# Cross-interaction tower kernel: the final per-tile sums redistributed between GpSimd and the Vector engine, with new semaphores for the handover

A Trainium2 kernel in raw Bass, reviewed for correctness before it was run.

## The reference

~~~python
import numpy as np
import jax
import jax.numpy as jnp
def _softmax(x, axis=-1):
    return jax.nn.softmax(x, axis=axis)
def _gelu(x):
    return jax.nn.gelu(x, approximate=True)
def _silu(x):
    return jax.nn.silu(x)
def _sigmoid(x):
    return jax.nn.sigmoid(x)
def _layernorm(x, axis=-1, eps=1e-05):
    m = jnp.mean(x, axis=axis, keepdims=True)
    v = jnp.var(x, axis=axis, keepdims=True)
    return (x - m) / jnp.sqrt(v + eps)
def _scatter_add(tgt, idx, src, axis=0):
    return tgt.at[idx].add(src)
def _segment_sum(src, seg, n):
    return jax.ops.segment_sum(src, seg, n)
kernel_name = 'mk_dlrm_tower_d1_rec_r8_de64e1'
def setup_inputs(seed: int=0):
    np.random.seed(seed)
    _w = jnp.asarray
    def _rec_inputs():
        import jax
        import jax.numpy as jnp
        _tk = jax.random.key(seed)
        dense_ctx = jax.random.normal(jax.random.fold_in(_tk, 190), (512, 16), jnp.float32)
        ids = jnp.stack([jax.random.randint(jax.random.fold_in(_tk, 200 + f), (512,), 0, v, jnp.int32) for f, v in enumerate([125000, 1250, 1250, 1000, 1250, 1250, 1000, 1250, 12500, 1250, 1250, 1000, 1000, 1250, 125000, 12500, 125000, 125000, 1000, 125000, 12500, 1000, 12500, 1000, 125000, 1250, 125000, 12500, 12500, 1000, 1250, 12500, 12500, 125000, 1250, 12500, 12500, 1250, 1000])], axis=1)
        tbl_0 = 0.05 * jax.random.normal(jax.random.fold_in(_tk, 500 + 0), (125000, 16), jnp.float32)
        tbl_1 = 0.05 * jax.random.normal(jax.random.fold_in(_tk, 500 + 1), (1250, 16), jnp.float32)
        tbl_2 = 0.05 * jax.random.normal(jax.random.fold_in(_tk, 500 + 2), (1250, 16), jnp.float32)
        tbl_3 = 0.05 * jax.random.normal(jax.random.fold_in(_tk, 500 + 3), (1000, 16), jnp.float32)
        tbl_4 = 0.05 * jax.random.normal(jax.random.fold_in(_tk, 500 + 4), (1250, 16), jnp.float32)
        tbl_5 = 0.05 * jax.random.normal(jax.random.fold_in(_tk, 500 + 5), (1250, 16), jnp.float32)
        tbl_6 = 0.05 * jax.random.normal(jax.random.fold_in(_tk, 500 + 6), (1000, 16), jnp.float32)
        tbl_7 = 0.05 * jax.random.normal(jax.random.fold_in(_tk, 500 + 7), (1250, 16), jnp.float32)
        tbl_8 = 0.05 * jax.random.normal(jax.random.fold_in(_tk, 500 + 8), (12500, 16), jnp.float32)
        tbl_9 = 0.05 * jax.random.normal(jax.random.fold_in(_tk, 500 + 9), (1250, 16), jnp.float32)
        tbl_10 = 0.05 * jax.random.normal(jax.random.fold_in(_tk, 500 + 10), (1250, 16), jnp.float32)
        tbl_11 = 0.05 * jax.random.normal(jax.random.fold_in(_tk, 500 + 11), (1000, 16), jnp.float32)
        tbl_12 = 0.05 * jax.random.normal(jax.random.fold_in(_tk, 500 + 12), (1000, 16), jnp.float32)
        tbl_13 = 0.05 * jax.random.normal(jax.random.fold_in(_tk, 500 + 13), (1250, 16), jnp.float32)
        tbl_14 = 0.05 * jax.random.normal(jax.random.fold_in(_tk, 500 + 14), (125000, 16), jnp.float32)
        tbl_15 = 0.05 * jax.random.normal(jax.random.fold_in(_tk, 500 + 15), (12500, 16), jnp.float32)
        tbl_16 = 0.05 * jax.random.normal(jax.random.fold_in(_tk, 500 + 16), (125000, 16), jnp.float32)
        tbl_17 = 0.05 * jax.random.normal(jax.random.fold_in(_tk, 500 + 17), (125000, 16), jnp.float32)
        tbl_18 = 0.05 * jax.random.normal(jax.random.fold_in(_tk, 500 + 18), (1000, 16), jnp.float32)
        tbl_19 = 0.05 * jax.random.normal(jax.random.fold_in(_tk, 500 + 19), (125000, 16), jnp.float32)
        tbl_20 = 0.05 * jax.random.normal(jax.random.fold_in(_tk, 500 + 20), (12500, 16), jnp.float32)
        tbl_21 = 0.05 * jax.random.normal(jax.random.fold_in(_tk, 500 + 21), (1000, 16), jnp.float32)
        tbl_22 = 0.05 * jax.random.normal(jax.random.fold_in(_tk, 500 + 22), (12500, 16), jnp.float32)
        tbl_23 = 0.05 * jax.random.normal(jax.random.fold_in(_tk, 500 + 23), (1000, 16), jnp.float32)
        tbl_24 = 0.05 * jax.random.normal(jax.random.fold_in(_tk, 500 + 24), (125000, 16), jnp.float32)
        tbl_25 = 0.05 * jax.random.normal(jax.random.fold_in(_tk, 500 + 25), (1250, 16), jnp.float32)
        tbl_26 = 0.05 * jax.random.normal(jax.random.fold_in(_tk, 500 + 26), (125000, 16), jnp.float32)
        tbl_27 = 0.05 * jax.random.normal(jax.random.fold_in(_tk, 500 + 27), (12500, 16), jnp.float32)
        tbl_28 = 0.05 * jax.random.normal(jax.random.fold_in(_tk, 500 + 28), (12500, 16), jnp.float32)
        tbl_29 = 0.05 * jax.random.normal(jax.random.fold_in(_tk, 500 + 29), (1000, 16), jnp.float32)
        tbl_30 = 0.05 * jax.random.normal(jax.random.fold_in(_tk, 500 + 30), (1250, 16), jnp.float32)
        tbl_31 = 0.05 * jax.random.normal(jax.random.fold_in(_tk, 500 + 31), (12500, 16), jnp.float32)
        tbl_32 = 0.05 * jax.random.normal(jax.random.fold_in(_tk, 500 + 32), (12500, 16), jnp.float32)
        tbl_33 = 0.05 * jax.random.normal(jax.random.fold_in(_tk, 500 + 33), (125000, 16), jnp.float32)
        tbl_34 = 0.05 * jax.random.normal(jax.random.fold_in(_tk, 500 + 34), (1250, 16), jnp.float32)
        tbl_35 = 0.05 * jax.random.normal(jax.random.fold_in(_tk, 500 + 35), (12500, 16), jnp.float32)
        tbl_36 = 0.05 * jax.random.normal(jax.random.fold_in(_tk, 500 + 36), (12500, 16), jnp.float32)
        tbl_37 = 0.05 * jax.random.normal(jax.random.fold_in(_tk, 500 + 37), (1250, 16), jnp.float32)
        tbl_38 = 0.05 * jax.random.normal(jax.random.fold_in(_tk, 500 + 38), (1000, 16), jnp.float32)
        _rk = jax.random.fold_in(_tk, 7)
        W_top1 = 0.05 * jax.random.normal(jax.random.fold_in(_tk, 801), (400, 512), jnp.float32)
        W_top2 = 0.0441942 * jax.random.normal(jax.random.fold_in(_tk, 802), (512, 256), jnp.float32)
        W_top3 = 0.0625 * jax.random.normal(jax.random.fold_in(_tk, 803), (256, 1), jnp.float32)
        b_top1 = jnp.zeros((512,), jnp.float32)
        b_top2 = jnp.zeros((256,), jnp.float32)
        return (dense_ctx, ids, tbl_0, tbl_1, tbl_2, tbl_3, tbl_4, tbl_5, tbl_6, tbl_7, tbl_8, tbl_9, tbl_10, tbl_11, tbl_12, tbl_13, tbl_14, tbl_15, tbl_16, tbl_17, tbl_18, tbl_19, tbl_20, tbl_21, tbl_22, tbl_23, tbl_24, tbl_25, tbl_26, tbl_27, tbl_28, tbl_29, tbl_30, tbl_31, tbl_32, tbl_33, tbl_34, tbl_35, tbl_36, tbl_37, tbl_38, W_top1, b_top1, W_top2, b_top2, W_top3)
    dense_ctx, ids, tbl_0, tbl_1, tbl_2, tbl_3, tbl_4, tbl_5, tbl_6, tbl_7, tbl_8, tbl_9, tbl_10, tbl_11, tbl_12, tbl_13, tbl_14, tbl_15, tbl_16, tbl_17, tbl_18, tbl_19, tbl_20, tbl_21, tbl_22, tbl_23, tbl_24, tbl_25, tbl_26, tbl_27, tbl_28, tbl_29, tbl_30, tbl_31, tbl_32, tbl_33, tbl_34, tbl_35, tbl_36, tbl_37, tbl_38, W_top1, b_top1, W_top2, b_top2, W_top3 = _rec_inputs()
    def _L0_rec_setup():
        import jax, jax.numpy as jnp
        import numpy as np
        B, F0, D = (256, 39, 16)
        CROSS = [128, 128, 128]
        key = jax.random.key(seed)
        k0, k1, k2, k3 = jax.random.split(key, 4)
        inputs = jax.random.normal(k0, (B, F0, D), dtype=jnp.float32)
        f0 = jax.random.normal(k1, (F0 * F0, CROSS[0]), dtype=jnp.float32) * 0.05
        f1 = jax.random.normal(k2, (CROSS[0] * F0, CROSS[1]), dtype=jnp.float32) * 0.05
        f2 = jax.random.normal(k3, (CROSS[1] * F0, CROSS[2]), dtype=jnp.float32) * 0.05
        return {'inputs': inputs, 'f0': f0, 'f1': f1, 'f2': f2}
    _L0_rec_all = _L0_rec_setup()
    _L0_rec_in = {k: v for k, v in _L0_rec_all.items() if k in ('f0', 'f1', 'f2')}
    del _L0_rec_all
    return {'dense_ctx': dense_ctx, 'ids': ids, 'tbl_0': tbl_0, 'tbl_1': tbl_1, 'tbl_2': tbl_2, 'tbl_3': tbl_3, 'tbl_4': tbl_4, 'tbl_5': tbl_5, 'tbl_6': tbl_6, 'tbl_7': tbl_7, 'tbl_8': tbl_8, 'tbl_9': tbl_9, 'tbl_10': tbl_10, 'tbl_11': tbl_11, 'tbl_12': tbl_12, 'tbl_13': tbl_13, 'tbl_14': tbl_14, 'tbl_15': tbl_15, 'tbl_16': tbl_16, 'tbl_17': tbl_17, 'tbl_18': tbl_18, 'tbl_19': tbl_19, 'tbl_20': tbl_20, 'tbl_21': tbl_21, 'tbl_22': tbl_22, 'tbl_23': tbl_23, 'tbl_24': tbl_24, 'tbl_25': tbl_25, 'tbl_26': tbl_26, 'tbl_27': tbl_27, 'tbl_28': tbl_28, 'tbl_29': tbl_29, 'tbl_30': tbl_30, 'tbl_31': tbl_31, 'tbl_32': tbl_32, 'tbl_33': tbl_33, 'tbl_34': tbl_34, 'tbl_35': tbl_35, 'tbl_36': tbl_36, 'tbl_37': tbl_37, 'tbl_38': tbl_38, 'W_top1': W_top1, 'b_top1': b_top1, 'W_top2': W_top2, 'b_top2': b_top2, 'W_top3': W_top3, 'L0_rec_f0': _L0_rec_in['f0'], 'L0_rec_f1': _L0_rec_in['f1'], 'L0_rec_f2': _L0_rec_in['f2']}
def reference(dense_ctx, ids, tbl_0, tbl_1, tbl_2, tbl_3, tbl_4, tbl_5, tbl_6, tbl_7, tbl_8, tbl_9, tbl_10, tbl_11, tbl_12, tbl_13, tbl_14, tbl_15, tbl_16, tbl_17, tbl_18, tbl_19, tbl_20, tbl_21, tbl_22, tbl_23, tbl_24, tbl_25, tbl_26, tbl_27, tbl_28, tbl_29, tbl_30, tbl_31, tbl_32, tbl_33, tbl_34, tbl_35, tbl_36, tbl_37, tbl_38, W_top1, b_top1, W_top2, b_top2, W_top3, L0_rec_f0, L0_rec_f1, L0_rec_f2):
    import jax
    import jax.numpy as jnp
    def _L0_rec_ref(inputs, f0, f1, f2):
        import jax, jax.numpy as jnp
        import numpy as np
        B, F0, D = (256, 39, 16)
        CROSS = [128, 128, 128]
        filters = [f0, f1, f2]
        x0 = inputs
        xk = inputs
        outs = []
        for W in filters:
            b, f, d = x0.shape
            g = xk.shape[1]
            z = jnp.einsum('bfd,bgd->bfgd', x0, xk).reshape(b, f * g, d)
            cur = jnp.einsum('bpd,pm->bmd', z, W)
            outs.append(cur)
            xk = cur
        result = jnp.concatenate(outs, axis=1)
        return jnp.sum(result, axis=-1)
    e = jnp.stack([tbl_0[ids[:, 0]], tbl_1[ids[:, 1]], tbl_2[ids[:, 2]], tbl_3[ids[:, 3]], tbl_4[ids[:, 4]], tbl_5[ids[:, 5]], tbl_6[ids[:, 6]], tbl_7[ids[:, 7]], tbl_8[ids[:, 8]], tbl_9[ids[:, 9]], tbl_10[ids[:, 10]], tbl_11[ids[:, 11]], tbl_12[ids[:, 12]], tbl_13[ids[:, 13]], tbl_14[ids[:, 14]], tbl_15[ids[:, 15]], tbl_16[ids[:, 16]], tbl_17[ids[:, 17]], tbl_18[ids[:, 18]], tbl_19[ids[:, 19]], tbl_20[ids[:, 20]], tbl_21[ids[:, 21]], tbl_22[ids[:, 22]], tbl_23[ids[:, 23]], tbl_24[ids[:, 24]], tbl_25[ids[:, 25]], tbl_26[ids[:, 26]], tbl_27[ids[:, 27]], tbl_28[ids[:, 28]], tbl_29[ids[:, 29]], tbl_30[ids[:, 30]], tbl_31[ids[:, 31]], tbl_32[ids[:, 32]], tbl_33[ids[:, 33]], tbl_34[ids[:, 34]], tbl_35[ids[:, 35]], tbl_36[ids[:, 36]], tbl_37[ids[:, 37]], tbl_38[ids[:, 38]]], axis=1)
    z = _L0_rec_ref(e, L0_rec_f0, L0_rec_f1, L0_rec_f2)
    z = z.reshape(z.shape[0], -1)
    h = jnp.concatenate([z, dense_ctx], axis=1)
    h = jnp.maximum(h @ W_top1 + b_top1, 0.0)
    h = jnp.maximum(h @ W_top2 + b_top2, 0.0)
    y = h @ W_top3
    return y
_drawn_inputs = setup_inputs
def setup_inputs(seed=0):
    import zlib
    import numpy as np
    out = dict(_drawn_inputs(seed))
    spreads = {'b_top1': (0.0, 0.613), 'b_top2': (0.0, 0.283)}
    factors = {'tbl_0': 4.765,
     'tbl_1': 4.903,
     'tbl_2': 4.496,
     'tbl_3': 4.794,
     'tbl_4': 4.988,
     'tbl_5': 4.911,
     'tbl_6': 4.6,
     'tbl_7': 4.852,
     'tbl_8': 5.236,
     'tbl_9': 4.488,
     'tbl_10': 5.269,
     'tbl_11': 4.776,
     'tbl_12': 4.494,
     'tbl_13': 4.474,
     'tbl_14': 4.574,
     'tbl_15': 4.706,
     'tbl_16': 5.181,
     'tbl_17': 4.683,
     'tbl_18': 5.015,
     'tbl_19': 4.791,
     'tbl_20': 4.872,
     'tbl_21': 4.899,
     'tbl_22': 4.822,
     'tbl_23': 4.729,
     'tbl_24': 4.702,
     'tbl_25': 4.448,
     'tbl_26': 4.964,
     'tbl_27': 5.022,
     'tbl_28': 4.622,
     'tbl_29': 4.382,
     'tbl_30': 4.942,
     'tbl_31': 4.407,
     'tbl_32': 4.793,
     'tbl_33': 4.623,
     'tbl_34': 4.855,
     'tbl_35': 4.643,
     'tbl_36': 4.867,
     'tbl_37': 4.99,
     'tbl_38': 5.136,
     'L0_rec_f1': 5.127,
     'L0_rec_f2': 8.0}
    for name, (base, spread) in spreads.items():
        noise = np.random.default_rng([zlib.crc32(name.encode()), seed]).standard_normal(out[name].shape)
        drawn = base * np.exp(spread * noise) if base else spread * noise
        out[name] = jnp.asarray(drawn.astype(out[name].dtype))
    for name, factor in factors.items():
        out[name] = (out[name] * factor).astype(out[name].dtype)
    return out
~~~

## The kernel before

This version passed the check below.

~~~python
from contextlib import ExitStack
import concourse.bass as bass
from concourse import mybir
B, F, D, M = 512, 39, 16, 128
FP = F + 1
TILE = 128
TB = TILE // D
TPC = 4
CHUNK = TPC * TILE
CB = CHUNK // D
GS = 3
GPC = -(-CB // GS)
EARLY = 6
GATHERS_AT = [range(6, 9), range(9, GPC), range(0, 3), range(3, 6)]
GROWS = GS * F
FULL = CB - (GS - 1) * GPC
NCH = B // CB
NT = NCH * TPC
SHIFTS = F // 2 + 1
SPT = 3
ZT = -(-SHIFTS // SPT)
ZROWS = [F * min(SPT, SHIFTS - SPT * t) for t in range(ZT)]
ZMAX = max(ZROWS)
NZ = 4
FG = 4
GROUPS = [list(range(f, min(f + FG, F))) for f in range(0, F, FG)]
NG = len(GROUPS)
OWNER = "DADADADADD"
DF = sum(len(g) for g, o in zip(GROUPS, OWNER) if o == "D")
AG = OWNER.count("A")
A_WIDTH = [len(g) * M for g, o in zip(GROUPS, OWNER) if o == "A"]
NY = 5
H1, H2 = 512, 256
KD = 16
LOADS = ZT + 1
PAIRS_AT = {(0, 0): 0, (0, 4): 1, (0, 6): 2, (0, 9): 3, (1, 4): 4, (1, 6): 5, (1, 9): 6}
WEIGH_AT = {(0, 6): 0, (0, 9): 1, (1, 2): 2, (1, 5): 3, (1, 9): 4, (2, 2): 5, (2, 5): 6}
TURN_AT = (2, 1)
def before(owner, g):
    mine = [GROUPS[i] for i in range(g) if OWNER[i] == owner]
    return len(mine), sum(len(x) for x in mine)
def tower_kernel(nc, args, out):
    fp32, f32r, i32 = mybir.dt.float32, mybir.dt.float32r, mybir.dt.int32
    ALU, ACT, AX = mybir.AluOpType, mybir.ActivationFunctionType, mybir.AxisListType
    ctx = ExitStack()
    with ctx:
        def sb(name, shape, dt=fp32):
            return ctx.enter_context(nc.sbuf_tensor(name, shape, dt))
        def ps(name, cols=512):
            return ctx.enter_context(nc.psum_tensor(name, [128, cols], fp32))
        def sem(name):
            return ctx.enter_context(nc.semaphore(name))
        ident = sb("ident", [128, 128])
        mask = sb("mask", [128, TB])
        base = sb("base", [GROWS, 1], i32)
        w0 = sb("w0", [ZMAX, ZT, M])
        w1h = sb("w1h", [128, F * M], f32r)
        w1l = sb("w1l", [128, F * M], f32r)
        w2 = sb("w2", [128, F, M])
        bias1 = sb("bias1", [128, H1 // 128])
        bias2 = sb("bias2", [128, H2 // 128])
        wt3 = sb("wt3", [128, H2 // 128])
        dense = sb("dense", [KD, B])
        ids_all = sb("ids_all", [GROWS, NCH, GPC], i32)
        rows_all = sb("rows_all", [GROWS, NCH, GPC], i32)
        rows_now = sb("rows_now", [GROWS, GPC], i32)
        emb = sb("emb", [GROWS, GPC, D])
        x0t = sb("x0t", [128, TPC, F])
        spread = sb("spread", [ZMAX, CHUNK])
        rot = sb("rot", [128, ZT, CHUNK])
        pairs = sb("pairs", [128, NZ, CHUNK])
        x1h = sb("x1h", [128, CHUNK], f32r)
        x1l = sb("x1l", [128, CHUNK], f32r)
        accd = sb("accd", [128, 2, 2, M])
        prod = sb("prod", [128, 2, AG, FG * M])
        sum4 = sb("sum4", [128, FG * M])
        sum2 = sb("sum2", [128, 2 * M])
        sum1 = sb("sum1", [128, 3, M])
        x2 = sb("x2", [128, 2, M])
        diag = sb("diag", [128, TPC, TB, FP])
        G = sb("G", [128, FP, B])
        out0 = sb("out0", [128, B])
        flat = G[:, :, :].rearrange("p f b -> p (f b)")
        w1raw = flat[:, 0:F * M]
        w0a = flat[0:ZMAX, F * M:F * M + ZT * M]
        w0b = flat[0:ZMAX, F * M + ZT * M:F * M + 2 * ZT * M]
        h1 = [rot[:, m, :] for m in range(H1 // 128)]
        wt1 = prod[:, :, :, :].rearrange("p a g n -> p (a g n)")[:, 0:4 * H1].rearrange("p (k n) -> p k n", k=4)
        wt2 = pairs[:, 0:2, :].rearrange("p a (k n) -> p (a k) n", n=H2)
        h2 = [pairs[:, 2 + m, :] for m in range(H2 // 128)]
        out2 = sum4
        y = spread[0:1, :]
        Y = [ps(f"Y{i}") for i in range(NY)]
        X1 = ps("X1")
        MISC = ps("MISC")
        XTB = ps("XTB")
        XT = XTB[:, 0:TPC * F].rearrange("p (k f) -> p k f", k=TPC)
        H2P = [Y[4], XTB]
        scratch_t = nc.dram_tensor("x0_scratch", (2 * F, CHUNK), fp32)
        scratch = scratch_t.ap()
        ids_in = sem("ids_in")
        const_in = sem("const_in")
        w0_in = sem("w0_in")
        w1_in = [sem(f"w1_in{i}") for i in range(2)]
        w2_in = sem("w2_in")
        mlp_in = sem("mlp_in")
        rows_ready = sem("rows_ready")
        rows_set = sem("rows_set")
        emb_in = sem("emb_in")
        scratch_in = sem("scratch_in")
        rot_in = sem("rot_in")
        w0_ready = sem("w0_ready")
        w1h_ready = sem("w1h_ready")
        w1l_ready = sem("w1l_ready")
        diag_clear = sem("diag_clear")
        pairs_ready = sem("pairs_ready")
        pairs_used = sem("pairs_used")
        xt_done = sem("xt_done")
        xt_ready = sem("xt_ready")
        diag_ready = sem("diag_ready")
        x1h_ready = sem("x1h_ready")
        x1l_ready = sem("x1l_ready")
        out0_ready = sem("out0_ready")
        y_done = sem("y_done")
        acc_step = sem("acc_step")
        prod_ready = sem("prod_ready")
        pool_step = sem("pool_step")
        g_done = sem("g_done")
        g_stored = sem("g_stored")
        out2_done = sem("out2_done")
        out2_ready = sem("out2_ready")
        h1_done = sem("h1_done")
        h1_act = sem("h1_act")
        h1_dve = sem("h1_dve")
        h2_done = sem("h2_done")
        h2_act = sem("h2_act")
        h2_dve = sem("h2_dve")
        y_sum = sem("y_sum")
        y_ready = sem("y_ready")
        stored = sem("stored")
        POOL_STEPS = AG + 3
        CONST_DMAS, MLP_DMAS = 2, 7
        def x2_count(t):
            return POOL_STEPS * t + POOL_STEPS
        def chunks(eng, body):
            body(0, first=True)
            with eng.Fori(1, NCH - 1) as c:
                body(c)
            body(NCH - 1, last=True)
        def group_cols(g):
            return slice(g * FG * M, min((g + 1) * FG, F) * M)
        block = ctx.enter_context(nc.Block())
        @block.sync
        def _(sp):
            def store_x0(c, before=None):
                sp.wait_ge(emb_in, c * (16 * GPC) + 16 * GPC)
                if before is not None:
                    sp.wait_ge(rot_in, before * (16 * LOADS) + 16 * LOADS)
                for s in range(GS):
                    n = GPC if s < GS - 1 else FULL
                    src = emb[s * F:(s + 1) * F, 0:n, :].rearrange("f i d -> f (i d)")
                    for copy in range(2):
                        sp.dma_start(scratch[copy * F:(copy + 1) * F, s * GPC * D:(s * GPC + n) * D],
                                     src).then_inc(scratch_in, 16)
            def load_x0(c, before=None):
                sp.wait_ge(scratch_in, c * (16 * 2 * GS) + 16 * 2 * GS)
                if before is not None:
                    sp.wait_ge(pairs_ready, before * ZT + ZT)
                for z in range(ZT):
                    sp.dma_start(rot[0:ZROWS[z], z, :],
                                 bass.AP(tensor=scratch_t, offset=SPT * z * CHUNK,
                                         ap=[[CHUNK, ZROWS[z] // F], [CHUNK, F], [1, CHUNK]])).then_inc(rot_in, 16)
                if before is not None:
                    sp.wait_ge(xt_done, c)
                sp.dma_start(spread[:, :], bass.AP(tensor=scratch_t, offset=0, ap=[[0, SPT], [CHUNK, F], [1, CHUNK]])
                             ).then_inc(rot_in, 16)
            sp.dma_start(ids_all[:, :, :].rearrange("p c i -> p (c i)"), args["ids"]).then_inc(ids_in, 16)
            sp.dma_start(base[:, :], args["base"]).then_inc(ids_in, 16)
            sp.dma_start(ident[:, :], args["c_ident"]).then_inc(const_in, 16)
            sp.dma_start(mask[:, :], args["c_mask"]).then_inc(const_in, 16)
            sp.dma_start(w0a, args["w0a"]).then_inc(w0_in, 16)
            sp.dma_start(w0b, args["w0b"]).then_inc(w0_in, 16)
            half = 5 * FG * M
            sp.dma_start(w1raw[:, 0:half], args["w1"][:, 0:half]).then_inc(w1_in[0], 16)
            sp.dma_start(w1raw[:, half:F * M], args["w1"][:, half:F * M]).then_inc(w1_in[1], 16)
            store_x0(0)
            load_x0(0)
            sp.dma_start(w2[:, :, :].rearrange("p f m -> p (f m)"), args["w2"]).then_inc(w2_in, 16)
            with sp.Fori(0, NCH - 1) as c:
                store_x0(c + 1, before=c)
                load_x0(c + 1, before=c)
            sp.dma_start(bias1[:, :], args["b1"]).then_inc(mlp_in, 16)
            sp.dma_start(bias2[:, :], args["b2"]).then_inc(mlp_in, 16)
            sp.dma_start(wt3[:, :], args["w3"]).then_inc(mlp_in, 16)
            sp.dma_start(dense[:, :], args["dense"]).then_inc(mlp_in, 16)
            sp.wait_ge(pool_step, POOL_STEPS * NT)
            w_top1 = args["W_top1"]
            sp.dma_start(wt1[:, 0:3, :], w_top1[0:3 * M, :].rearrange("(k p) n -> p k n", p=128)).then_inc(mlp_in, 16)
            sp.dma_start(wt1[0:KD, 3, :], w_top1[3 * M:3 * M + KD, :]).then_inc(mlp_in, 16)
            sp.dma_start(wt2, args["W_top2"].rearrange("(k p) n -> p k n", p=128)).then_inc(mlp_in, 16)
            sp.wait_ge(y_ready, 1)
            sp.dma_start(out.rearrange("b o -> o b"), y).then_inc(stored, 16)
            sp.wait_ge(stored, 16)
        @block.gpsimd
        def _(pool):
            def set_rows(c, first=False):
                if not first:
                    pool.wait_ge(emb_in, c * (16 * GPC))
                    pool.wait_ge(scratch_in, c * (16 * 2 * GS))
                nc.gpsimd.tensor_copy(rows_now[:, :], rows_all[:, bass.ds(c, 1), :].rearrange("p o i -> p (o i)")
                                      ).then_inc(rows_set, 1)
            def gather(i):
                n = GROWS if i < FULL else GROWS - F
                nc.gpsimd.indirect_dma_start(
                    out=emb[0:n, i, :], out_offset=None, in_=args["tables"],
                    in_offset=bass.IndirectOffsetOnAxis(ap=rows_now[0:n, i:i + 1], axis=0)).then_inc(emb_in, 16)
            def body(c, first=False, gathers=(True, True)):
                for k in range(TPC):
                    t = c * TPC + k
                    par = k % 2
                    fresh = first and k < 2
                    if k == 2 and gathers[1]:
                        set_rows(c + 3)
                        pool.wait_ge(rows_set, c + 4)
                    pool.wait_ge(prod_ready, t * AG + 2)
                    nc.gpsimd.tensor_tensor(sum4[:, :], prod[:, par, 0, :], prod[:, par, 1, :],
                                            ALU.add).then_inc(pool_step, 1)
                    if gathers[k // 2]:
                        for i in GATHERS_AT[k]:
                            gather(i)
                    for a in range(2, AG):
                        n = A_WIDTH[a]
                        pool.wait_ge(prod_ready, t * AG + a + 1)
                        pool.wait_ge(pool_step, t * POOL_STEPS + a - 1)
                        nc.gpsimd.tensor_tensor(sum4[:, 0:n], sum4[:, 0:n], prod[:, par, a, 0:n],
                                                ALU.add).then_inc(pool_step, 1)
                    pool.wait_ge(pool_step, t * POOL_STEPS + AG - 1)
                    nc.gpsimd.tensor_tensor(sum2[:, :], sum4[:, 0:2 * M], sum4[:, 2 * M:4 * M],
                                            ALU.add).then_inc(pool_step, 1)
                    pool.wait_ge(pool_step, t * POOL_STEPS + AG)
                    nc.gpsimd.tensor_tensor(sum1[:, 0, :], sum2[:, 0:M], sum2[:, M:2 * M],
                                            ALU.add).then_inc(pool_step, 1)
                    pool.wait_ge(acc_step, t * DF + DF)
                    nc.gpsimd.tensor_tensor(sum1[:, 1, :], accd[:, par, 0, :], accd[:, par, 1, :],
                                            ALU.add).then_inc(pool_step, 1)
                    pool.wait_ge(pool_step, t * POOL_STEPS + AG + 2)
                    if not fresh:
                        pool.wait_ge(g_done, t - 1)
                    nc.gpsimd.tensor_tensor(x2[:, par, :], sum1[:, 0, :], sum1[:, 1, :],
                                            ALU.add).then_inc(pool_step, 1)
            pool.wait_ge(ids_in, 32)
            nc.gpsimd.tensor_tensor(rows_all[:, :, :].rearrange("p c i -> p (c i)"),
                                    ids_all[:, :, :].rearrange("p c i -> p (c i)"),
                                    base[:, :].to_broadcast([GROWS, NCH * GPC]), ALU.add).then_inc(rows_ready, 1)
            pool.wait_ge(rows_ready, 1)
            for c in range(3):
                set_rows(c, first=c == 0)
                pool.wait_ge(rows_set, c + 1)
                for i in range(GPC if c < 2 else EARLY):
                    gather(i)
            body(0, first=True)
            with pool.Fori(1, NCH - 3) as c:
                body(c)
            body(NCH - 3, gathers=(True, False))
            with pool.Fori(NCH - 2, NCH) as c:
                body(c, gathers=(False, False))
        @block.scalar
        def _(act):
            def keep_xt(c, part):
                tiles = slice(0, TPC - 1) if part == 0 else slice(TPC - 1, TPC)
                act.wait_ge(xt_done, c + 1)
                nc.scalar.copy(x0t[:, tiles, :], XT[:, tiles, :]).then_inc(xt_ready, 1)
            def fill_diag(half):
                for b in range(half * TB // 2, (half + 1) * TB // 2):
                    rows = slice(b * D // 32 * 32, b * D // 32 * 32 + 32)
                    done = nc.scalar.activation(diag[rows, :, b, 0:F], XT[rows, :, :], ACT.Copy,
                                                scale=mask[rows, b:b + 1])
                if half:
                    done.then_inc(diag_ready, 1)
            def x1_high(c, part):
                cols = slice(0, CHUNK - TILE) if part == 0 else slice(CHUNK - TILE, CHUNK)
                act.wait_ge(pairs_used, c * ZT + ZT)
                if part == 1:
                    act.wait_ge(out0_ready, c + 1)
                nc.scalar.copy(x1h[:, cols], X1[:, cols]).then_inc(x1h_ready, 1)
            def store_g(t):
                act.wait_ge(g_done, t + 1)
                nc.scalar.copy(G[:, :, bass.ds(t * TB, TB)].rearrange("p f b -> p b f"),
                               MISC[:, 0:FP * TB].rearrange("p (b f) -> p b f", f=FP)).then_inc(g_stored, 1)
            def body(c, first=False, last=False):
                for k in range(TPC):
                    t = c * TPC + k
                    par = k % 2
                    if k == 0 and not first:
                        act.wait_ge(y_done, t * NG)
                        x1_high(c, 1)
                    if k == TPC - 1 and not last:
                        act.wait_ge(y_done, t * NG)
                        x1_high(c + 1, 0)
                    if not (first and k < 2):
                        store_g(t - 2)
                    for g in range(NG):
                        if OWNER[g] != "A":
                            continue
                        a = before("A", g)[0]
                        if a == 0:
                            act.wait_ge(xt_ready, c * 2 + (1 if k < TPC - 1 else 2))
                            if not (first and k < 2):
                                act.wait_ge(pool_step, x2_count(t - 2))
                        act.wait_ge(y_done, t * NG + g + 1)
                        for i, f in enumerate(GROUPS[g]):
                            done = nc.scalar.activation(
                                prod[:, par, a, i * M:(i + 1) * M], Y[(k * NG + g) % NY][:, i * M:(i + 1) * M],
                                ACT.Copy, scale=x0t[:, k, f:f + 1])
                        done.then_inc(prod_ready, 1)
                        if a == 0 and k == 0 and not first:
                            act.wait_ge(acc_step, t * DF)
                            act.wait_ge(prod_ready, t * AG)
                            keep_xt(c, 1)
                        if a < 2 and k == 1 and not first:
                            fill_diag(a)
                        if a == 1 and k == TPC - 1 and not last:
                            act.wait_ge(acc_step, t * DF)
                            act.wait_ge(prod_ready, t * AG)
                            keep_xt(c + 1, 0)
            for g in range(NG):
                act.wait_ge(w1_in[g // 5], 16)
                nc.scalar.copy(w1h[:, group_cols(g)], w1raw[:, group_cols(g)]).then_inc(w1h_ready, 1)
            keep_xt(0, 0)
            keep_xt(0, 1)
            act.wait_ge(diag_clear, 2)
            fill_diag(0)
            fill_diag(1)
            x1_high(0, 0)
            x1_high(0, 1)
            chunks(act, body)
            store_g(NT - 2)
            store_g(NT - 1)
            act.wait_ge(mlp_in, 16 * MLP_DMAS)
            for m in range(1, H1 // 128, 2):
                act.wait_ge(h1_done, m + 1)
                nc.scalar.activation(h1[m], Y[m][:, :], ACT.Relu, bias=bias1[:, m:m + 1]).then_inc(h1_act, 1)
            act.wait_ge(h2_done, 2)
            nc.scalar.activation(h2[1], H2P[1][:, :], ACT.Relu, bias=bias2[:, 1:2]).then_inc(h2_act, 1)
        @block.vector
        def _(dve):
            def form_pairs(c, z, first=False):
                rows = ZROWS[z]
                dve.wait_ge(rot_in, c * (16 * LOADS) + 16 * LOADS)
                if not first or z >= NZ:
                    dve.wait_ge(pairs_used, c * ZT + (z - NZ + 1))
                nc.vector.tensor_tensor(pairs[0:rows, z % NZ, :], rot[0:rows, z, :], spread[0:rows, :],
                                        ALU.mult).then_inc(pairs_ready, 1)
            def x1_low(c, part):
                cols = slice(0, CHUNK - TILE) if part == 0 else slice(CHUNK - TILE, CHUNK)
                dve.wait_ge(x1h_ready, c * 2 + part + 1)
                nc.vector.tensor_tensor(x1l[:, cols], X1[:, cols], x1h[:, cols].bitcast(fp32),
                                        ALU.subtract).then_inc(x1l_ready, 1)
            def sum_out0(c):
                nc.vector.tensor_reduce(out0[:, bass.ds(c * CB, CB)], X1[:, :].rearrange("p (b d) -> p b d", d=D),
                                        AX.X, ALU.add).then_inc(out0_ready, 1)
            def body(c, first=False, last=False):
                for k in range(TPC):
                    t = c * TPC + k
                    par = k % 2
                    dve.wait_ge(xt_ready, c * 2 + (1 if k < TPC - 1 else 2))
                    if not (first and k < 2):
                        dve.wait_ge(pool_step, x2_count(t - 2))
                    for g in range(NG):
                        if OWNER[g] != "D":
                            continue
                        n = before("D", g)[1]
                        dve.wait_ge(y_done, t * NG + g + 1)
                        for i, f in enumerate(GROUPS[g]):
                            acc = accd[:, par, (n + i) % 2, :]
                            src = Y[(k * NG + g) % NY][:, i * M:(i + 1) * M]
                            if n + i < 2:
                                nc.vector.tensor_scalar(acc, src, x0t[:, k, f:f + 1], None,
                                                        ALU.mult).then_inc(acc_step, 1)
                            else:
                                dve.wait_ge(acc_step, t * DF + n + i - 1)
                                nc.vector.scalar_tensor_tensor(
                                    out=acc, in0=src, scalar=x0t[:, k, f:f + 1], in1=acc,
                                    op0=ALU.mult, op1=ALU.add).then_inc(acc_step, 1)
                        if (k, g) == (0, 0) and not first:
                            x1_low(c, 1)
                        if (k, g) in PAIRS_AT and not last:
                            form_pairs(c + 1, PAIRS_AT[k, g])
                        if (k, g) == (TPC - 1, 2) and not last:
                            x1_low(c + 1, 0)
                        if (k, g) == (TPC - 1, 6) and not last:
                            sum_out0(c + 1)
            nc.vector.memset(diag[:, :, :, :], 0.0).then_inc(diag_clear, 1)
            dve.wait_ge(diag_clear, 1)
            dve.wait_ge(const_in, 16 * CONST_DMAS)
            nc.vector.tensor_copy(diag[:, :, :, F], mask[:, :].rearrange("p (o b) -> p o b", o=1)
                                  .to_broadcast([128, TPC, TB])).then_inc(diag_clear, 1)
            dve.wait_ge(w0_in, 32)
            nc.vector.tensor_tensor(w0[:, :, :].rearrange("p z m -> p (z m)"), w0a, w0b, ALU.add).then_inc(w0_ready, 1)
            for g in range(NG):
                dve.wait_ge(w1h_ready, g + 1)
                nc.vector.tensor_tensor(w1l[:, group_cols(g)], w1raw[:, group_cols(g)],
                                        w1h[:, group_cols(g)].bitcast(fp32), ALU.subtract).then_inc(w1l_ready, 1)
            for z in range(ZT):
                form_pairs(0, z, first=True)
            x1_low(0, 0)
            sum_out0(0)
            x1_low(0, 1)
            chunks(dve, body)
            dve.wait_ge(out2_done, 1)
            nc.vector.tensor_copy(out2[:, :], X1[:, :]).then_inc(out2_ready, 1)
            dve.wait_ge(mlp_in, 16 * MLP_DMAS)
            for m in range(0, H1 // 128, 2):
                dve.wait_ge(h1_done, m + 1)
                nc.vector.tensor_scalar(h1[m], Y[m][:, :], bias1[:, m:m + 1], 0.0, ALU.add,
                                        ALU.max).then_inc(h1_dve, 1)
            dve.wait_ge(h2_done, 1)
            nc.vector.tensor_scalar(h2[0], H2P[0][:, :], bias2[:, 0:1], 0.0, ALU.add, ALU.max).then_inc(h2_dve, 1)
            dve.wait_ge(y_sum, 1)
            nc.vector.tensor_copy(y, MISC[0:1, :]).then_inc(y_ready, 1)
        @block.tensor
        def _(pe):
            def weigh_pairs(c, z, first=False):
                pe.wait_ge(pairs_ready, c * ZT + z + 1)
                if z == 0 and not first:
                    pe.wait_ge(x1l_ready, c * 2)
                rows = ZROWS[z]
                nc.tensor.matmul(X1[:, :], w0[0:rows, z, :], pairs[0:rows, z % NZ, :],
                                 start=(z == 0), stop=(z == ZT - 1)).then_inc(pairs_used, 1)
            def await_x0(c, first=False):
                pe.wait_ge(rot_in, c * (16 * LOADS) + 16 * LOADS)
                if not first:
                    pe.wait_ge(diag_ready, c)
            def turn_x0():
                for k in range(TPC):
                    done = nc.tensor.transpose(XT[:, k, :], spread[0:F, k * TILE:(k + 1) * TILE], ident[0:F, 0:F])
                done.then_inc(xt_done, 1)
            def g_part(t, c, k, first=False):
                pe.wait_ge(pool_step, x2_count(t))
                pe.wait_ge(diag_ready, c + 1)
                if not first:
                    pe.wait_ge(g_stored, t)
                nc.tensor.matmul(MISC[:, 0:FP * TB], x2[:, k % 2, :], diag[:, k, :, :].rearrange("p b f -> p (b f)"),
                                 start=True, stop=True).then_inc(g_done, 1)
            def bank_free(c, k, g, first):
                q = k * NG + g - NY
                if q < 0 and first:
                    return
                t = c * TPC + (q // NG)
                gg = q % NG
                if OWNER[gg] == "D":
                    pe.wait_ge(acc_step, t * DF + (before("D", gg)[1] + len(GROUPS[gg])))
                else:
                    pe.wait_ge(prod_ready, t * AG + (before("A", gg)[0] + 1))
            def body(c, first=False, last=False):
                for k in range(TPC):
                    if k == 0:
                        pe.wait_ge(x1l_ready, c * 2 + 1)
                    if k == TPC - 1:
                        pe.wait_ge(x1l_ready, c * 2 + 2)
                    for g in range(NG):
                        if first and k == 0:
                            pe.wait_ge(w1l_ready, g + 1)
                        if (k, g) == TURN_AT and not last:
                            await_x0(c + 1)
                        bank_free(c, k, g, first)
                        out_y = Y[(k * NG + g) % NY][:, 0:len(GROUPS[g]) * M]
                        cols = group_cols(g)
                        here = slice(k * TILE, (k + 1) * TILE)
                        nc.tensor.matmul(out_y, x1h[:, here], w1h[:, cols], start=True, stop=False)
                        nc.tensor.matmul(out_y, x1h[:, here], w1l[:, cols], start=False, stop=False)
                        nc.tensor.matmul(out_y, x1l[:, here], w1h[:, cols], start=False,
                                         stop=True).then_inc(y_done, 1)
                        if (k, g) in WEIGH_AT and not last:
                            weigh_pairs(c + 1, WEIGH_AT[k, g])
                        if (k, g) == TURN_AT and not last:
                            turn_x0()
                        if g == 8 and not (first and k == 0):
                            if k == 0:
                                g_part(c * TPC - 1, c - 1, TPC - 1)
                            else:
                                g_part(c * TPC + k - 1, c, k - 1, first=first and k == 1)
            pe.wait_ge(const_in, 16 * CONST_DMAS)
            await_x0(0, first=True)
            turn_x0()
            pe.wait_ge(w0_ready, 1)
            for z in range(ZT):
                weigh_pairs(0, z, first=True)
            chunks(pe, body)
            g_part(NT - 1, NCH - 1, TPC - 1)
            pe.wait_ge(w2_in, 16)
            pe.wait_ge(g_stored, NT)
            for f in range(F):
                done = nc.tensor.matmul(X1[:, :], w2[:, f, :], G[:, f, :], start=(f == 0), stop=(f == F - 1))
            done.then_inc(out2_done, 1)
            pe.wait_ge(mlp_in, 16 * MLP_DMAS)
            for part, (rows, src) in enumerate([(M, out0[:, :]), (M, G[:, F, :]), (KD, dense[:, :]),
                                                (M, out2[:, :])]):
                if part == 3:
                    pe.wait_ge(out2_ready, 1)
                kt = [0, 1, 3, 2][part]
                for m in range(H1 // 128):
                    done = nc.tensor.matmul(Y[m][:, :], wt1[0:rows, kt, m * 128:(m + 1) * 128], src,
                                            start=(part == 0), stop=(part == 3))
                    if part == 3:
                        done.then_inc(h1_done, 1)
            for m in range(H2 // 128):
                for kt in range(H1 // 128):
                    if m == 0:
                        if kt % 2:
                            pe.wait_ge(h1_act, kt // 2 + 1)
                        else:
                            pe.wait_ge(h1_dve, kt // 2 + 1)
                    done = nc.tensor.matmul(H2P[m][:, :], wt2[:, kt, m * 128:(m + 1) * 128], h1[kt],
                                            start=(kt == 0), stop=(kt == H1 // 128 - 1))
                done.then_inc(h2_done, 1)
            pe.wait_ge(h2_dve, 1)
            nc.tensor.matmul(MISC[0:1, :], wt3[:, 0:1], h2[0], start=True, stop=False)
            pe.wait_ge(h2_act, 1)
            nc.tensor.matmul(MISC[0:1, :], wt3[:, 1:2], h2[1], start=False, stop=True).then_inc(y_sum, 1)
def constants(np, sizes):
    mask = np.zeros((128, TB), np.float32)
    mask[np.arange(128), np.arange(128) // D] = 1.0
    first = np.cumsum([0] + sizes[:-1]).astype(np.int32)
    return {"c_mask": mask, "c_ident": np.eye(128, dtype=np.float32), "base": np.tile(first, GS).reshape(GROWS, 1)}
def kernel(**inputs):
    import numpy as _np
    import concourse.bacc as _bacc
    from concourse import mybir as _mybir
    from concourse.bass_utils import run_bass_kernel_spmd as _run
    a = {k: _np.asarray(v) for k, v in inputs.items()}
    w0 = a["L0_rec_f0"].reshape(F, F, M)
    w0a = _np.zeros((ZMAX, ZT, M), _np.float32)
    w0b = _np.zeros((ZMAX, ZT, M), _np.float32)
    for s in range(SHIFTS):
        f = _np.arange(F)
        rows = (s % SPT) * F + f
        w0a[rows, s // SPT] = w0[f, (f + s) % F]
        if s:
            w0b[rows, s // SPT] = w0[(f + s) % F, f]
    ids = _np.zeros((GS, F, NCH, GPC), a["ids"].dtype)
    by_chunk = a["ids"].reshape(NCH, CB, F).transpose(2, 0, 1)
    for s in range(GS):
        part = by_chunk[:, :, s * GPC:(s + 1) * GPC]
        ids[s, :, :, 0:part.shape[2]] = part
    tables = [a[f"tbl_{f}"] for f in range(F)]
    arrays = {"tables": _np.concatenate(tables, axis=0)}
    arrays.update(constants(_np, [t.shape[0] for t in tables]))
    arrays.update({
        "ids": ids.reshape(GROWS, NCH * GPC),
        "w0a": w0a.reshape(ZMAX, ZT * M), "w0b": w0b.reshape(ZMAX, ZT * M),
        "w1": a["L0_rec_f1"].reshape(F, M, M).transpose(1, 0, 2).reshape(M, F * M),
        "w2": a["L0_rec_f2"].reshape(F, M, M).transpose(1, 0, 2).reshape(M, F * M),
        "W_top1": a["W_top1"], "W_top2": a["W_top2"],
        "b1": a["b_top1"].reshape(H1 // 128, 128).T, "b2": a["b_top2"].reshape(H2 // 128, 128).T,
        "w3": a["W_top3"].reshape(H2 // 128, 128).T, "dense": a["dense_ctx"].T,
    })
    nc = _bacc.Bacc("TRN2", target_bir_lowering=False, num_devices=1)
    placed, args = {}, {}
    for name, v in arrays.items():
        v = _np.ascontiguousarray(v)
        placed[f"in_{name}"] = v
        args[name] = nc.dram_tensor(f"in_{name}", v.shape, _mybir.dt.from_np(v.dtype), kind="ExternalInput").ap()
    out = nc.dram_tensor("out_y", (B, 1), _mybir.dt.float32, kind="ExternalOutput").ap()
    tower_kernel(nc, args, out)
    r = _run(nc, [placed], core_ids=[0])
    return r.results[0]["out_y"]
~~~

## The change

The change shortens GpSimd's per-tile chain from seven steps to five. GpSimd now only folds the Scalar engine's products into a double-buffered `sum1`. The Vector engine adds its own two accumulators in place and later adds `sum1` to form `x2`. Both merges for tile t-1 run in the middle of tile t, after groups 4 and 6, so that `x2` is ready before the tensor engine's `g_part` after group 8.

~~~diff
--- before.py
+++ after.py
@@ -34,8 +34,9 @@
 KD = 16
 LOADS = ZT + 1
 PAIRS_AT = {(0, 0): 0, (0, 4): 1, (0, 6): 2, (0, 9): 3, (1, 4): 4, (1, 6): 5, (1, 9): 6}
 WEIGH_AT = {(0, 6): 0, (0, 9): 1, (1, 2): 2, (1, 5): 3, (1, 9): 4, (2, 2): 5, (2, 5): 6}
+MERGE_AT = 4, 6
 TURN_AT = (2, 1)
 def before(owner, g):
     mine = [GROUPS[i] for i in range(g) if OWNER[i] == owner]
     return len(mine), sum(len(x) for x in mine)
@@ -74,9 +75,9 @@
         accd = sb("accd", [128, 2, 2, M])
         prod = sb("prod", [128, 2, AG, FG * M])
         sum4 = sb("sum4", [128, FG * M])
         sum2 = sb("sum2", [128, 2 * M])
-        sum1 = sb("sum1", [128, 3, M])
+        sum1 = sb("sum1", [128, 2, M])
         x2 = sb("x2", [128, 2, M])
         diag = sb("diag", [128, TPC, TB, FP])
         G = sb("G", [128, FP, B])
         out0 = sb("out0", [128, B])
@@ -124,8 +125,10 @@
         y_done = sem("y_done")
         acc_step = sem("acc_step")
         prod_ready = sem("prod_ready")
         pool_step = sem("pool_step")
+        pair_summed = sem("pair_summed")
+        x2_ready = sem("x2_ready")
         g_done = sem("g_done")
         g_stored = sem("g_stored")
         out2_done = sem("out2_done")
         out2_ready = sem("out2_ready")
@@ -137,11 +140,11 @@
         h2_dve = sem("h2_dve")
         y_sum = sem("y_sum")
         y_ready = sem("y_ready")
         stored = sem("stored")
-        POOL_STEPS = AG + 3
+        POOL_STEPS = AG + 1
         CONST_DMAS, MLP_DMAS = 2, 7
-        def x2_count(t):
+        def summed(t):
             return POOL_STEPS * t + POOL_STEPS
         def chunks(eng, body):
             body(0, first=True)
             with eng.Fori(1, NCH - 1) as c:
@@ -192,9 +195,9 @@
             sp.dma_start(bias1[:, :], args["b1"]).then_inc(mlp_in, 16)
             sp.dma_start(bias2[:, :], args["b2"]).then_inc(mlp_in, 16)
             sp.dma_start(wt3[:, :], args["w3"]).then_inc(mlp_in, 16)
             sp.dma_start(dense[:, :], args["dense"]).then_inc(mlp_in, 16)
-            sp.wait_ge(pool_step, POOL_STEPS * NT)
+            sp.wait_ge(x2_ready, NT)
             w_top1 = args["W_top1"]
             sp.dma_start(wt1[:, 0:3, :], w_top1[0:3 * M, :].rearrange("(k p) n -> p k n", p=128)).then_inc(mlp_in, 16)
             sp.dma_start(wt1[0:KD, 3, :], w_top1[3 * M:3 * M + KD, :]).then_inc(mlp_in, 16)
             sp.dma_start(wt2, args["W_top2"].rearrange("(k p) n -> p k n", p=128)).then_inc(mlp_in, 16)
@@ -237,17 +240,11 @@
                     pool.wait_ge(pool_step, t * POOL_STEPS + AG - 1)
                     nc.gpsimd.tensor_tensor(sum2[:, :], sum4[:, 0:2 * M], sum4[:, 2 * M:4 * M],
                                             ALU.add).then_inc(pool_step, 1)
                     pool.wait_ge(pool_step, t * POOL_STEPS + AG)
-                    nc.gpsimd.tensor_tensor(sum1[:, 0, :], sum2[:, 0:M], sum2[:, M:2 * M],
-                                            ALU.add).then_inc(pool_step, 1)
-                    pool.wait_ge(acc_step, t * DF + DF)
-                    nc.gpsimd.tensor_tensor(sum1[:, 1, :], accd[:, par, 0, :], accd[:, par, 1, :],
-                                            ALU.add).then_inc(pool_step, 1)
-                    pool.wait_ge(pool_step, t * POOL_STEPS + AG + 2)
                     if not fresh:
-                        pool.wait_ge(g_done, t - 1)
-                    nc.gpsimd.tensor_tensor(x2[:, par, :], sum1[:, 0, :], sum1[:, 1, :],
+                        pool.wait_ge(x2_ready, t - 1)
+                    nc.gpsimd.tensor_tensor(sum1[:, par, :], sum2[:, 0:M], sum2[:, M:2 * M],
                                             ALU.add).then_inc(pool_step, 1)
             pool.wait_ge(ids_in, 32)
             nc.gpsimd.tensor_tensor(rows_all[:, :, :].rearrange("p c i -> p (c i)"),
                                     ids_all[:, :, :].rearrange("p c i -> p (c i)"),
@@ -305,9 +302,9 @@
                         a = before("A", g)[0]
                         if a == 0:
                             act.wait_ge(xt_ready, c * 2 + (1 if k < TPC - 1 else 2))
                             if not (first and k < 2):
-                                act.wait_ge(pool_step, x2_count(t - 2))
+                                act.wait_ge(pool_step, summed(t - 2))
                         act.wait_ge(y_done, t * NG + g + 1)
                         for i, f in enumerate(GROUPS[g]):
                             done = nc.scalar.activation(
                                 prod[:, par, a, i * M:(i + 1) * M], Y[(k * NG + g) % NY][:, i * M:(i + 1) * M],
@@ -358,15 +355,26 @@
                                         ALU.subtract).then_inc(x1l_ready, 1)
             def sum_out0(c):
                 nc.vector.tensor_reduce(out0[:, bass.ds(c * CB, CB)], X1[:, :].rearrange("p (b d) -> p b d", d=D),
                                         AX.X, ALU.add).then_inc(out0_ready, 1)
+            def merge_own(t, par):
+                dve.wait_ge(acc_step, t * DF + DF)
+                nc.vector.tensor_tensor(accd[:, par, 0, :], accd[:, par, 0, :], accd[:, par, 1, :],
+                                        ALU.add).then_inc(pair_summed, 1)
+            def merge_x2(t, par, fresh=False):
+                dve.wait_ge(pair_summed, t + 1)
+                dve.wait_ge(pool_step, summed(t))
+                if not fresh:
+                    dve.wait_ge(g_done, t - 1)
+                nc.vector.tensor_tensor(x2[:, par, :], accd[:, par, 0, :], sum1[:, par, :],
+                                        ALU.add).then_inc(x2_ready, 1)
             def body(c, first=False, last=False):
                 for k in range(TPC):
                     t = c * TPC + k
                     par = k % 2
                     dve.wait_ge(xt_ready, c * 2 + (1 if k < TPC - 1 else 2))
                     if not (first and k < 2):
-                        dve.wait_ge(pool_step, x2_count(t - 2))
+                        dve.wait_ge(x2_ready, t - 1)
                     for g in range(NG):
                         if OWNER[g] != "D":
                             continue
                         n = before("D", g)[1]
@@ -381,8 +389,12 @@
                                 dve.wait_ge(acc_step, t * DF + n + i - 1)
                                 nc.vector.scalar_tensor_tensor(
                                     out=acc, in0=src, scalar=x0t[:, k, f:f + 1], in1=acc,
                                     op0=ALU.mult, op1=ALU.add).then_inc(acc_step, 1)
+                        if g == MERGE_AT[0] and not (first and k == 0):
+                            merge_own(t - 1, 1 - par)
+                        if g == MERGE_AT[1] and not (first and k == 0):
+                            merge_x2(t - 1, 1 - par, fresh=first and k < 3)
                         if (k, g) == (0, 0) and not first:
                             x1_low(c, 1)
                         if (k, g) in PAIRS_AT and not last:
                             form_pairs(c + 1, PAIRS_AT[k, g])
@@ -406,8 +418,10 @@
             x1_low(0, 0)
             sum_out0(0)
             x1_low(0, 1)
             chunks(dve, body)
+            merge_own(NT - 1, (NT - 1) % 2)
+            merge_x2(NT - 1, (NT - 1) % 2)
             dve.wait_ge(out2_done, 1)
             nc.vector.tensor_copy(out2[:, :], X1[:, :]).then_inc(out2_ready, 1)
             dve.wait_ge(mlp_in, 16 * MLP_DMAS)
             for m in range(0, H1 // 128, 2):
@@ -435,9 +449,9 @@
                 for k in range(TPC):
                     done = nc.tensor.transpose(XT[:, k, :], spread[0:F, k * TILE:(k + 1) * TILE], ident[0:F, 0:F])
                 done.then_inc(xt_done, 1)
             def g_part(t, c, k, first=False):
-                pe.wait_ge(pool_step, x2_count(t))
+                pe.wait_ge(x2_ready, t + 1)
                 pe.wait_ge(diag_ready, c + 1)
                 if not first:
                     pe.wait_ge(g_stored, t)
                 nc.tensor.matmul(MISC[:, 0:FP * TB], x2[:, k % 2, :], diag[:, k, :, :].rearrange("p b f -> p (b f)"),
~~~

## The check

The check is the build for the chip, then a run in the instruction-level simulator with its race detector on. The run must end, and the outputs must be finite and agree with the reference within bounds. The ways it can end:

A. it passes
B. a data race: two accesses to the same memory (SBUF, PSUM or DRAM) that nothing orders, a PSUM bank conflict among them
C. a semaphore race: a wait that different increments can meet, or an increment or clear that is not ordered with a wait and can change what the wait sees
D. deadlock or hang: instructions wait on each other for ever, whether the build finds the cycle, the simulator stops, or the run times out
E. NaN or inf turns up in an output or on the way
F. wrong values: finite, but they differ from the reference by more than the check allows
G. a read of memory that was never written or still holds another tile's data, or an access out of bounds
H. the build refuses the kernel: no space, an operand or instruction that the hardware rules do not allow, or a check of the builder such as low-precision accumulation
I. the chip stops the program with an error

## The review, before the run

Constants: NG=10, AG=4, DF=23, TPC=4, NCH=16, NT=64, so `POOL_STEPS = AG + 1` is 5.

**GpSimd counts.** A tile increments `pool_step` once for the first add, twice for a=2 and a=3, once for `sum2` and once for `sum1`, which is 5. The waits inside the tile ask for 5t+1, 5t+2, 5t+3 and 5t+4, each the number of steps issued so far. `sum4` is rewritten in tile t+1 after the wait for 5t+4, so the `sum2` read has ended. `sum2` is rewritten after the wait for 5(t+1)+3, which includes the `sum1` step of tile t.

**`sum1[par]`.** GpSimd writes it; `merge_x2(t)` reads it after `dve.wait_ge(pool_step, summed(t))` = 5t+5. The rewrite two tiles later is held by `pool.wait_ge(x2_ready, t - 1)`, which means merges 0..t-2 are done. Tiles 0 and 1 skip it rightly through `fresh`.

**`accd`.** Only the Vector engine touches it now. `merge_own` waits for acc_step ≥ t·23+23, the whole tile. `merge_x2` waits for `pair_summed` ≥ t+1. Tile t reuses the slot after `dve.wait_ge(x2_ready, t - 1)`, which covers both reads of tile t-2. The parity is right: `1 - par` is the parity of t-1 even at k=0, since TPC is even.

**`x2[par]`.** `g_part(t)` waits for x2_ready ≥ t+1. `merge_x2(t)` waits for g_done ≥ t-1, so `g_part(t-2)` has finished reading. `fresh=first and k < 3` exempts merges 0 and 1 only; merge 2 waits for g_done ≥ 1.

**Trips.** In-loop merges cover tiles 0..62. The two calls after `chunks(dve, body)` cover 63. `pair_summed` and `x2_ready` therefore end at 64, matching `sp.wait_ge(x2_ready, NT)`. Groups 4 and 6 belong to "D", so the `continue` does not skip them.

**Deadlock.** This deserves the least trust, because GpSimd and the Vector engine wait on each other. At tile t, group 6, the Vector engine needs GpSimd tile t-1. That needs Scalar products of tile t-1 and x2_ready ≥ t-2, produced by the Vector engine in tile t-2. The g_done ≥ t-2 it also needs comes from `g_part(t-3)` at PE tile t-2. PE's `g_part(t-1)` follows group 8 of tile t, and the Vector engine needs only group 6. The Scalar engine's `store_g(t-2)` needs PE tile t-1.

The `set_rows(c + 3)` wait at k=2 needs `store_x0(c+2)`. That rests on gathers issued by GpSimd at k=0,1 and on chunk c's pairs and transposes, made in chunk c-1. Every edge points backwards.

**Orderings formerly carried by GpSimd's last step.**
- `prod` reuse still has `summed(t - 2)`, after all GpSimd reads of it.
- `wt1` over `prod` and `wt2` over `pairs` wait for x2_ready = 64. The Vector engine reaches that only after GpSimd tile 63 and the last `y_done`, behind every `weigh_pairs`.
- `out2` over `sum4`: the Vector engine has itself waited for `summed(63)`.
- GpSimd dropped its `acc_step` and `g_done` waits, but no longer touches `accd` or `x2`.
- `keep_xt` has its own `acc_step` wait. `fill_diag` follows `store_g`'s `g_done` wait. `G` over `w1raw` follows PE's `w1l_ready` waits.

**PSUM.** The merges use only SBUF. `MISC` remains under `g_done` and `g_stored`; the `X1`, `XTB` and `Y` waits are unchanged.

**Semaphore races.** `pair_summed` and `x2_ready` are each raised only by the Vector engine, one per tile, and never cleared.

**Build and operands.** `sum1` shrinks from 3M to 2M columns. All merge operands are fp32 [128,128] starting at partition 0, so the Trainium skill's VectorE page hazard for inputs in different quadrants does not arise. No use of `x2_count` remains. Symbolic waits stay positive from c=1.

**Uninitialised data and numerics.** Every `sum1` and `accd` slot is written in full before a merge reads it. The sum is still (accd0+accd1) plus the product sum, in fp32.

Chances: A 94%, B 2%, C 0.5%, D 1.5%, E 0.3%, F 0.7%, G 0.3%, H 0.6%, I 0.1%.

Forecast: A

## The result

The version passed the check.

## Which parts matter

Each of these was run through the same check:

- the change without its part at lines 196 to 249 (from `sp.wait_ge(pool_step, POOL_STEPS * NT)`) of the kernel before: failed with a data race ("RaceCondition: Single-core race (core 0) / WRITE(accd) without proper synchronization with prior op READ(accd) which is Pool instruction #46, but this WRITE is only synchronized with Pool instructions through #19. / Prior Instruction I-253 :  PL TensorTensor wait:S[acc_step]>=23 out=[dt.float32@sum1_set+128:[[256, 128], [1, 128]]] in=[dt.float32@accd_set:[[512, 128], [1, 128]], dt.float32@accd_set+128:[[512, 128], [1, 128]]] op=AluOpType.add  update:S[pool_step]++1")

## Why

The change moves ownership of two buffers. Each old ordering through GpSimd's last step had to be replaced or become unnecessary.

**`accd`.** In the old code GpSimd read both accumulators in its sixth step of a tile. The Vector engine now merges them in place in `merge_own`, guarded only by `dve.wait_ge(acc_step, t * DF + DF)`. That guard is enough because no other engine touches `accd`.

The left-out run decides this. With the part from the SP wait to the GpSimd chain omitted, GpSimd kept `sum1[:, 1, :] = accd[:, par, 0, :] + accd[:, par, 1, :]`, and the check failed with a data race on `accd`. The read named there waits for acc_step>=23. With DF = 23 that is the read of tile 0, slot 0.

The message does not print the write's operands. In code order the first Vector write to that slot afterwards is `merge_own(0, 0)`, made in tile 1, and it waits for no GpSimd count. The next reuse, in tile 2, would not have been covered either: `summed(0)` is 5, and the `accd` read was GpSimd's sixth step.

**`sum1` to `x2`.** `dve.wait_ge(pool_step, summed(t))` is the one new edge from GpSimd to the Vector merge. GpSimd raises `pool_step` five times per tile: three adds into `sum4`, one into `sum2`, one into `sum1`. `POOL_STEPS = AG + 1` matches that.

Leaving it at AG + 3 would strand GpSimd in tile 1. Its first add there brings the count to 6. Its next wait on `pool_step`, for 7 + 1 = 8, stands before every later increment (not run).

**`x2` and the tensor engine.** `merge_x2(t)` raises `x2_ready` to t+1, and `g_part` waits for exactly that with `pe.wait_ge(x2_ready, t + 1)`. Two in-loop facts matter.

- `MERGE_AT = 4, 6` names groups owned by "D". A group owned by "A" would be skipped by `continue`, and `x2_ready` would not rise there (not run).
- The merge of t-1 comes after group 6. On the tensor engine `g_part(t-1)` stands after group 8's matmuls and before group 9's. If the merge stood after the Vector engine's work on group 9, that work would wait for group 9's `y_done`. The tensor engine could not raise it, being held in `g_part` before group 9 until the merge raised `x2_ready`: a deadlock (not run).

**Ends of the loop.** In-loop merges cover tiles 0 to 62, and the two calls after `chunks(dve, body)` cover 63. `x2_ready` therefore reaches 64, as `sp.wait_ge(x2_ready, NT)` and the last `g_part` need. That SP wait still covers GpSimd's last reads of `prod`, because `merge_x2(63)` itself waited for pool_step 320.

**Slot reuse.** `pool.wait_ge(x2_ready, t - 1)` protects `sum1[par]`. The Vector wait of the same form protects `accd[par]`. `dve.wait_ge(g_done, t - 1)` protects `x2[par]`. Each requires that work on tile t-2 has ended, which is right for two slots.

**Numerics.** The result is the same fp32 expression as before, `(accd0 + accd1)` plus the product sum, with the final operands in the other order.

**Not settled.** The three reuse waits may be redundant. Tensor work of tile t comes after `g_part(t-2)` in code order, so a `y_done` of tile t already implies x2_ready of at least t-1, and its matmul stands behind that of `g_part(t-2)`. No run leaves out one of these waits alone, and none leaves out `pair_summed`, so the evidence does not show that each is needed.

## On a chip

The pass says nothing about whether the change is faster. The Trainium skill's SBUF page says a Vector instruction with two SBUF inputs contends with GpSimd instructions that read SBUF, and both new merges have two SBUF inputs. No timing of either version was shown.

## The review in hindsight

The forecast was right. The deciding step was the ownership claim for `accd`: "Only the Vector engine touches it now." The left-out run confirms it from the other side: put the old GpSimd read back and a Vector write to `accd` races with it.

The review also listed what GpSimd's last step used to order and found for each a replacement or a reason that none was needed: "GpSimd dropped its `acc_step` and `g_done` waits, but no longer touches `accd` or `x2`." That closed the likeliest source of a race.

It gave least trust to deadlock and closed it with tile numbers: "PE's `g_part(t-1)` follows group 8 of tile t, and the Vector engine needs only group 6." That matches the code order on both engines. No run shown tests that margin apart from the pass itself. No real flaw stands out.

## What to carry to other kernels

When work on a buffer moves from one engine to another, check that the old engine's accesses are gone as well as that the new ones are guarded. Here, restoring GpSimd's old read of `accd` beside the Vector engine's in-place merge made a data race. The merge's wait on `acc_step`, which the Vector engine itself raises, does not by itself hold the merge's write back until another engine's read of the buffer has ended.
